# A change to a kernel

A Trainium2 kernel in raw Bass. Each change is traced through the code before it is run; then its result is given, and at the end why.

## The inputs

From the reference program:

~~~python
kernel_name = 'mk_macaron_d1_jaxref_r8_10ee32'
_drawn_inputs = setup_inputs
def setup_inputs(seed: int=0):
    np.random.seed(seed)
    _w = jnp.asarray
    def _L0_attn_setup():
        import jax, jax.numpy as jnp
        import numpy as np
        HEADS = 16
        DIM_HEAD = 64
        B, T, C = (4, 256, 128)
        def apply_rope(x):
            d = x.shape[-1]
            seq_len = x.shape[1]
            inv_freq = 1.0 / 10000.0 ** (jnp.arange(0, d, 2, dtype=jnp.float32) / d)
            pos = jnp.arange(seq_len, dtype=jnp.float32)
            ang = pos[:, None] * inv_freq[None, :]
            sin = jnp.sin(ang)[None]
            cos = jnp.cos(ang)[None]
            x1, x2 = (x[..., 0::2], x[..., 1::2])
            rot = jnp.stack([x1 * cos - x2 * sin, x1 * sin + x2 * cos], axis=-1)
            return rot.reshape(x.shape)
        key = jax.random.key(seed)
        ks = jax.random.split(key, 6)
        inner = HEADS * DIM_HEAD
        w = 0.02
        return {'x': jax.random.normal(ks[0], (B, T, C), dtype=jnp.float32), 'Wq': jax.random.normal(ks[1], (C, inner), dtype=jnp.float32) * w, 'Wk': jax.random.normal(ks[2], (C, inner), dtype=jnp.float32) * w, 'Wv': jax.random.normal(ks[3], (C, inner), dtype=jnp.float32) * w, 'Wo': jax.random.normal(ks[4], (inner, C), dtype=jnp.float32) * w, 'bo': jnp.zeros((C,), dtype=jnp.float32)}
    _L0_attn_in = _L0_attn_setup()
    def _L0_ffn_setup():
        import jax, jax.numpy as jnp
        import numpy as np
        B, S, D = (4, 256, 128)
        E, F = (8, 512)
        key = jax.random.key(seed)
        ks = jax.random.split(key, 5)
        x = jax.random.normal(ks[0], (B, S, D), dtype=jnp.float32)
        switch_w = jax.random.normal(ks[1], (D, E), dtype=jnp.float32) * D ** (-0.5)
        switch_b = jnp.zeros((E,), dtype=jnp.float32)
        w1 = jax.random.normal(ks[2], (E, D, F), dtype=jnp.float32) * D ** (-0.5)
        b1 = jnp.zeros((E, F), dtype=jnp.float32)
        w2 = jax.random.normal(ks[3], (E, F, D), dtype=jnp.float32) * F ** (-0.5)
        b2 = jnp.zeros((E, D), dtype=jnp.float32)
        return {'x': x, 'switch_w': switch_w, 'switch_b': switch_b, 'w1': w1, 'b1': b1, 'w2': w2, 'b2': b2}
    _L0_ffn_in = _L0_ffn_setup()
    _d = {'L0_attn_x': _L0_attn_in['x'], 'L0_attn_Wq': _L0_attn_in['Wq'], 'L0_attn_Wk': _L0_attn_in['Wk'], 'L0_attn_Wv': _L0_attn_in['Wv'], 'L0_attn_Wo': _L0_attn_in['Wo'], 'L0_attn_bo': _L0_attn_in['bo'], 'L0_ffn_switch_w': _L0_ffn_in['switch_w'], 'L0_ffn_switch_b': _L0_ffn_in['switch_b'], 'L0_ffn_w1': _L0_ffn_in['w1'], 'L0_ffn_b1': _L0_ffn_in['b1'], 'L0_ffn_w2': _L0_ffn_in['w2'], 'L0_ffn_b2': _L0_ffn_in['b2']}
    _x0 = _d['L0_attn_x']
    _d['L0_attn_x'] = jax.random.normal(jax.random.fold_in(jax.random.key(seed), 1), (8, 512, 128), dtype=_x0.dtype)
    del _x0
    return _d
def setup_inputs(seed=0):
    import zlib
    import numpy as np
    out = dict(_drawn_inputs(seed))
    spreads = {'L0_attn_bo': (0.0, 0.1),
     'L0_ffn_switch_b': (0.0, 0.1),
     'L0_ffn_b1': (0.0, 0.297),
     'L0_ffn_b2': (0.0, 0.1)}
    factors = {'L0_attn_Wq': 8.0, 'L0_attn_Wk': 8.0, 'L0_attn_Wv': 3.143, 'L0_attn_Wo': 2.935}
    for name, (base, spread) in spreads.items():
        noise = np.random.default_rng([zlib.crc32(name.encode()), seed]).standard_normal(out[name].shape)
        drawn = base * np.exp(spread * noise) if base else spread * noise
        out[name] = jnp.asarray(drawn.astype(out[name].dtype))
    for name, factor in factors.items():
        out[name] = (out[name] * factor).astype(out[name].dtype)
    return out
~~~

## The kernel

This version passes the check below. Parts that the changes do not touch are left out, as marked.

~~~python
from contextlib import ExitStack
import numpy as np
import concourse.bass as bass
from concourse import mybir
B, T, D = 8, 512, 128
TILE = 128
NJ = T // TILE
N = B * T
HEADS, DH = 16, 64
PAIRS = HEADS // 2
EX, F = 8, 512
FC = F // 128
RING = 8
SLOTS = -(-(N // TILE + EX - 1) // RING) * RING
REGION = N + TILE
SPARE = SLOTS - N // TILE
# ... lines 17 to 22 stand in the diff
NG = 2 * len(SUPER)
def macaron_kernel(nc, x, wq, wk, wv, wo, bo, sw, sb_, w1, b1, w2, b2,
                   c_ident, c_mask, c_upper, c_rope, c_small, c_slots, out):
    f32, f32r, bf16, i32 = mybir.dt.float32, mybir.dt.float32r, mybir.dt.bfloat16, mybir.dt.int32
    ALU, ACT, AX = mybir.AluOpType, mybir.ActivationFunctionType, mybir.AxisListType
    ds = bass.ds
    ctx = ExitStack()
    with ctx:
        def sb(name, shape, dt=f32):
            return ctx.enter_context(nc.sbuf_tensor(name, shape, dt))
        def sem(name):
            return ctx.enter_context(nc.semaphore(name))
        region = nc.dram_tensor("routed_rows", [ROWS, ROW], f32).ap()
        x1 = nc.dram_tensor("x_after_ffn1", [N, D], f32).ap()
        ident = sb("ident", [128, 128])
# ... lines 38 to 42 left out
        rope = sb("rope", [128, 4, T])
        small = sb("small", [128, 2, NJ, EX])
        sbias = sb("sbias", [128, NJ, EX])
        slot_c = sb("slot_c", [1, SLOTS + SLOTS * EX + EX * EX + EX * 32])
        tokens = sb("tokens", [128, N // TILE], i32)
        bo_bc = sb("bo_bc", [128, D])
        swt = sb("swt", [128, EX])
        w1s = sb("w1s", [128, 2, EX * F], f32r)
        w2s = sb("w2s", [128, EX, FC, D])
        b1s = sb("b1s", [2, EX * F], f32r)
        b2s = sb("b2s", [2, EX * D], f32r)
# ... lines 54 to 64 stand in the diff
        var = sb("var", [128, NJ])
        rstd = sb("rstd", [128, NJ])
        mhalf = sb("mhalf", [128, NJ])
        xT = sb("xT", [128, T])
# ... lines 69 to 74 left out
        first = sb("first", [128, NJ])
        oh = sb("oh", [128, NJ, EX])
        ohb = sb("ohb", [128, NJ, EX], bf16)
        ohsum = sb("ohsum", [128, EX])
        cum = sb("cum", [128, EX])
# ... lines 80 to 86 stand in the diff
        ends = sb("ends", [1, EX])
        skip = sb("skip", [1, EX])
# ... lines 89 to 93 left out
        QT = [sb(f"qT{i}", [128, T]) for i in range(2)]
        KT = [sb(f"kT{i}", [128, T]) for i in range(2)]
        cosq, sinq, cosk, sink = [sb(n, [128, T]) for n in ("x_cosq", "x_sinq", "x_cosk", "x_sink")]
        P = [sb(f"P{i}", [128, 512]) for i in range(3)]
        ge, ge2 = [P[i][0:1, 0:SLOTS * EX].rearrange("p (s e) -> p s e", e=EX) for i in range(2)]
        cmp32 = P[2][0:1, 0:EX * 32].rearrange("p (e s) -> p e s", s=32)
        PT = [sb(f"PT{i}", [128, 512]) for i in range(2)]
        V = [sb(f"V{i}", [128, NJ, 128]) for i in range(2)]
        O = [sb(f"O{i}", [128, NJ, 2, DH]) for i in range(2)]
# ... lines 103 to 108 stand in the diff
        flatV = [t[:, :, :].rearrange("p j d -> p (j d)") for t in V]
        flatO = [t[:, :, :, :].rearrange("p j h d -> p (j h d)") for t in O]
        XS = [t[:, 0:ROW] for t in (*QT, *KT, sinq, cosk, *flatV)]
# ... lines 112 to 115 left out
        OUT = [OT[:, 128 * i:128 * i + 128] for i in range(4)]
# ... lines 117 to 137 stand in the diff
            "proj_q", "proj_k", "proj_v", "q_read", "k_read", "v_read", "q_parts", "k_parts", "q_roped", "k_roped")]
        s_S, s_max, s_exp, s_T, s_pt, s_av, s_norm, s_ot, s_ote, s_wo, s_x2, s_bo = [sem("a_" + n) for n in (
            "scores", "max", "exp", "PT", "PT_out", "AV", "norm", "OT", "OT_out", "wo", "x2", "bo")]
        def wait(e, s, v):
            if not isinstance(v, int) or v > 0:
                e.wait_ge(s, v)
        def wait_here(e, s, v):
            wait(e, s, v)
            e.sem_inc(tick, 1)
# ... lines 147 to 150 left out
        for w, dst, k in ((wq, wqk, 0), (wk, wqk, 2), (wv, wvs, 0)):
            for h in range(2):
                cols = slice(512 * h, 512 * h + 512)
                chunks.append((w[:, cols], dst[:, k, cols], dst[:, k + 1, cols]))
# ... lines 155 to 176 stand in the diff
            last.then_inc(done, 1)
        def act_xT(e, n, bankT):
            e.wait_ge(r_t, n + 1)
            wait(e, r_lg, n)
            nc.scalar.activation(xT[:, :], bankT[:, :], ACT.Copy).then_inc(r_xt, 1)
        def pe_logits(e, n, bankL):
            e.wait_ge(r_xt, n + 1)
            for j in range(NJ):
                last = nc.tensor.matmul(bankL[:, EX * j:EX * j + EX], xT[:, 128 * j:128 * j + 128], swt[:, :],
                                        start=True, stop=True)
            last.then_inc(r_lg, 1)
        def dve_route(e, n, bankL):
# ... lines 189 to 205 left out
            V_.tensor_copy(cumb[:, :], cum[:, :]).then_inc(r_oh, 1)
        def act_exp(e, n):
            e.wait_ge(r_d, n + 1)
            nc.scalar.activation(lexp[:, :, :], ldiff[:, :, :], ACT.Exp).then_inc(r_ex, 1)
        def pe_rank(e, n, bankR):
            e.wait_ge(r_oh, n + 1)
            R = bankR[:, 0:NJ * EX]
            nc.tensor.matmul(R, onesb[:, :], cumb[:, :].unsqueeze(1).broadcast_to([128, NJ, EX]), start=True, stop=False)
            for j in range(NJ - 1):
                nc.tensor.matmul(bankR[:, EX * (j + 1):NJ * EX], onesb[:, :],
                                 ohb[:, j:j + 1, :].broadcast_to([128, NJ - 1 - j, EX]), start=False, stop=False)
            nc.tensor.matmul(R, upperb[:, :], ohb[:, :, :], start=False, stop=True).then_inc(r_rk, 1)
# ... lines 218 to 224 stand in the diff
            V_.tensor_tensor(cum[:, :], cum[:, :], ohsum[:, :], ALU.add)
            V_.drain()
            V_.tensor_reduce(posf[:, :], rk[:, :, :], AX.X, ALU.add)
            e.wait_ge(r_ex, n + 1)
# ... lines 229 to 234 left out
            V_.tensor_copy(pos[par][:, :], posf[:, :]).then_inc(r_pos, 1)
        def pool_scatter(e, n, par):
            wait_here(e, r_pos, n + 1)
            for j in range(NJ):
                nc.gpsimd.indirect_dma_start(region, bass.IndirectOffsetOnAxis(ap=pos[par][:, j:j + 1], axis=0),
                                             PL[par][:, j, :], None).then_inc(r_sc[par], 16)
# ... lines 241 to 243 left out
        def dve_table(e, k):
# ... lines 245 to 273 left out
            V_.tensor_tensor(sl_r[:, :], sl_r[:, :], jota, ALU.add)
            V_.tensor_copy(slot_expert[:, :], sl_e[:, :])
            V_.drain()
# ... lines 277 to 283 stand in the diff
                e.dma_start(region[ds(row, TILE), :], pad[:, :]).then_inc(r_pad, 16)
        def stepped(engine, step, lag):
            for j in range(RING):
# ... lines 287 to 292 left out
        def tile_at(j, lo=0):
            return not isinstance(j, int) or lo <= j < SLOTS
        def uses(k, j, ring):
            return j // ring + (k * (SLOTS // ring) + 1)
        def expert_of(engine, j):
            return engine.value_load(slot_expert[0:1, ds(j, 1)], min_val=0, max_val=EX - 1)
        def experts_sp(e, k):
            e.wait_ge(r_pad, 16 * EX * (k + 1))
            if k == 0:
                e.wait_ge(spare_st, 16 * SPARE)
            def step(j, s):
                wait_here(e, e_o, k * SLOTS + j - (RING - 1))
                row = nc.sync.value_load(slot_row[0:1, ds(j, 1)], min_val=0, max_val=ROWS - TILE)
                e.dma_start(XS[s], region[ds(row, TILE), :]).then_inc(e_ld[s], 16)
            stepped(nc.sync, step, 0)
        def experts_pe(e, k):
            J = k * SLOTS
            def tx(j, s):
# ... lines 311 to 318 stand in the diff
                hi, lo = w1s[:, 0, ds(ex * F, F)], w1s[:, 1, ds(ex * F, F)]
# ... lines 320 to 322 left out
                nc.tensor.matmul(bS[s][:, :], onesr[:, :], b1s[:, ds(ex * F, F)], start=False, stop=True).then_inc(e_h, 1)
            def hidden_T(j, s):
                e.wait_ge(e_g, J + j + 1)
                wait(e, e_ge, J + j - 1)
                for c in range(FC):
# ... lines 328 to 335 stand in the diff
                    nc.tensor.matmul(bY[:, 0:D], GT[s % 4][:, 128 * c:128 * c + 128],
# ... lines 337 to 351 stand in the diff
            def split(j, s):
                e.wait_ge(e_tx, J + j + 1)
                wait(e, e_h, J + j - 1)
                nc.vector.tensor_copy(XH[s % 2][:, :], bJ[:, 0:128])
                nc.vector.drain()
                nc.vector.tensor_tensor(XL[s % 2][:, :], bJ[:, 0:128], XH[s % 2][:, :], ALU.subtract).then_inc(e_xs, 1)
            def last(j, s):
# ... lines 359 to 362 left out
                nc.vector.scalar_tensor_tensor(OUT[s % 4], bY[:, 0:D], XS[s][:, GATE:GATE + 1], XS[s][:, XX:XX + D],
                                               ALU.mult, ALU.add).then_inc(e_o, 1)
# ... lines 365 to 406 left out
        def idx(b, p):
            return b * PAIRS + p
# ... lines 409 to 415 stand in the diff
            nc.tensor.matmul(bJ[:, :], W[:, o, :], xTb[:, 1, :], start=False, stop=False)
            nc.tensor.matmul(bJ[:, :], W[:, o + 1, :], xTb[:, 0, :], start=False, stop=True)\
                .then_inc(s_pq if which == "q" else s_pk, 1)
        def pe_proj_v(pair):
            hi, lo = wvs[:, 0, ds(pair * 128, 128)], wvs[:, 1, ds(pair * 128, 128)]
            for j in range(NJ):
                o_, c = bJ[:, 128 * j:128 * j + 128], slice(128 * j, 128 * j + 128)
                nc.tensor.matmul(o_, xTb[:, 0, c], hi, start=True, stop=False)
                nc.tensor.matmul(o_, xTb[:, 0, c], lo, start=False, stop=False)
                last = nc.tensor.matmul(o_, xTb[:, 1, c], hi, start=False, stop=True)
            last.then_inc(s_pv, 1)
        def pe_scores(e, i, par, g):
# ... lines 428 to 433 left out
            S = bS[g % 3]
# ... lines 435 to 440 left out
        def pe_PT(e, i, g):
# ... lines 442 to 445 left out
            for c in range(w):
                last = nc.tensor.transpose(bT[g % 2][:, 128 * c:128 * c + 128], P[g % 3][:, 128 * c:128 * c + 128], ident[:, :])
            last.then_inc(s_T, 1)
        def pe_AV(e, i, par, g):
            G_ = i * NG + g
            e.wait_ge(s_pt, G_ + 1)
            if g == 0:
                e.wait_ge(s_vr, i + 1)
                wait(e, s_norm, i)
            hh = g // 3
            for qt, c0, nb in SUPER[g % 3]:
                u = 4 * hh + qt
                for kb in range(nb):
                    last = nc.tensor.matmul(bO[:, DH * u:DH * u + DH], PT[g % 2][:, c0 + 128 * kb:c0 + 128 * kb + 128],
                                            V[par][:, kb, DH * hh:DH * hh + DH], start=(kb == 0), stop=(kb == nb - 1))
            last.then_inc(s_av, 1)
        def pe_OT(e, i, par):
            e.wait_ge(s_norm, i + 1)
            e.wait_ge(s_vr, i + 2)
            for j in range(NJ):
                last = nc.tensor.transpose(bJ[:, 128 * j:128 * j + 128], O[par][:, j, :, :].rearrange("p h d -> p (h d)"), ident[:, :])
            last.then_inc(s_ot, 1)
        def pe_Wo(e, i, pair, batch, final):
            e.wait_ge(s_ote, i + 1)
            first_ = isinstance(pair, int) and pair == 0
            if first_:
                wait(e, s_x2, batch)
            for j in range(NJ):
                last = nc.tensor.matmul(bY[:, 128 * j:128 * j + 128], OT[:, 128 * j:128 * j + 128],
# ... lines 475 to 530 stand in the diff
            pe_proj_v(0)
            pe_scores(e, 0, 0, 0)
            pe_scores(e, 0, 0, 1)
            attention(nc.tensor, body)
# ... lines 535 to 541 stand in the diff
            e.wait_ge(r_oh, B + 8)
            pe_rank(e, B + 7, bJ)
        def dve_max(e, i, par, g):
            e.wait_ge(s_S, i * NG + g + 1)
            for qt, c0, nb in SUPER[g % 3]:
                u = 4 * (g // 3) + qt
                last = nc.vector.tensor_reduce(nmax[par][:, u:u + 1], bS[g % 3][:, c0:c0 + 128 * nb], AX.X, ALU.max, negate=True)
            last.then_inc(s_max, 1)
        swap = [c ^ 1 for c in range(32)]
        def dve_rope(e, n, which):
            done, free, read, parts = (s_pq, s_qt, s_qr, s_qv) if which == "q" else (s_pk, s_kt, s_kr, s_kv)
            C_, S_, o = (cosq, sinq, 0) if which == "q" else (cosk, sink, 2)
            e.wait_ge(done, n + 1)
            wait(e, free, n)
            nc.vector.tensor_tensor(C_[:, :], bJ[:, :], rope[:, o, :], ALU.mult)
            nc.vector.stream_shuffle(S_[:, :], bJ[:, :], mask=swap).then_inc(read, 1)
            e.wait_ge(read, n + 1)
            nc.vector.tensor_tensor(S_[:, :], S_[:, :], rope[:, o + 1, :], ALU.mult).then_inc(parts, 1)
        def dve_x2(e, b1_):
            e.wait_ge(s_wo, b1_ * PAIRS)
            e.wait_ge(s_bo, b1_)
# ... lines 563 to 569 stand in the diff
                nc.vector.reciprocal(rinv[:, :], rsum[par][:, :])
# ... lines 571 to 575 left out
            def body(b, p, s, peeled):
# ... lines 577 to 607 stand in the diff
            def exps(i, par, g):
                G_ = i * NG + g
                e.wait_ge(s_max, G_ + 1)
                wait(e, s_T, G_ - 2)
                for qt, c0, nb in SUPER[g % 3]:
                    u = 4 * (g // 3) + qt
                    last = nc.scalar.activation(P[g % 3][:, c0:c0 + 128 * nb], bS[g % 3][:, c0:c0 + 128 * nb], ACT.Exp,
                                                bias=nmax[par][:, u:u + 1], accum_out=rsum[par][:, u:u + 1])
                last.then_inc(s_exp, 1)
            def pt_out(i, g):
                G_ = i * NG + g
                e.wait_ge(s_T, G_ + 1)
                wait(e, s_av, G_ - 1)
                w = 128 * sum(nb for _, _, nb in SUPER[g % 3])
                nc.scalar.activation(PT[g % 2][:, 0:w], bT[g % 2][:, 0:w], ACT.Copy).then_inc(s_pt, 1)
            def v_out(n, par):
                e.wait_ge(s_pv, n + 1)
                wait(e, s_av, (n - 1) * NG)
                nc.scalar.activation(V[par][:, :, :], bJ[:, :].rearrange("p (j d) -> p j d", j=NJ), ACT.Copy).then_inc(s_vr, 1)
            def ot_out(i):
# ... lines 628 to 654 stand in the diff
            ot_out(B * PAIRS - 1)
            act_xT(e, B + 7, bJ)
            act_exp(e, B + 7)
        def pool_attention(e):
            def add(n, par, which):
                parts, done, dst, C_, S_ = (s_qv, s_qt, QT, cosq, sinq) if which == "q" else (s_kv, s_kt, KT, cosk, sink)
# ... lines 661 to 741 stand in the diff
        @block.scalar
        def _(act):
# ... lines 744 to 749 left out
            def high(c):
                act.wait_ge(raw_ld[c % 2], 16 * (c // 2 + 1))
                nc.scalar.activation(chunks[c][1], raw[c % 2][:, :], ACT.Copy).then_inc(raw_hi, 1)
                if c + 1 >= 2 and c + 1 < NCH:
                    act.wait_ge(raw_lo, c)
                    act.dma_start(raw[(c + 1) % 2][:, :], chunks[c + 1][0]).then_inc(raw_ld[(c + 1) % 2], 16)
            act.wait_ge(w2_ld, 64)
            nc.scalar.activation(bias_hl[:, 0, :], bias_raw[:, :], ACT.Copy).then_inc(bias_hi, 1)
            high(0)
            for b in range(B):
                act_xT(act, b, bJ)
                act_exp(act, b)
                if b < NCH - 1:
                    high(b + 1)
            for c in range(B + 1, NCH):
# ... lines 765 to 773 stand in the diff
            all_meet(act, 3)
        @block.gpsimd
        def _(pool):
# ... lines 777 to 783 left out
            nc.gpsimd.dma_start(identb[:, :], c_ident).then_inc(bias_ld, 16)
# ... lines 785 to 792 left out
                nc.gpsimd.dma_start(b2s[r:r + 1, :].rearrange("o (a c) -> o a c", c=8).bitcast(f32), bias_hl[:, r, 32:40].bitcast(f32)).then_inc(bias_ld, 16)
# ... lines 794 to 811 stand in the diff
            all_meet(pool, 3)
# ... lines 813 to 839 stand in the diff
            all_meet(dve, 2)
            experts_dve(dve, 1)
# ... lines 842 to 854 stand in the diff
            pe.wait_ge(r_tab, 1)
            pe.wait_ge(raw_lo, EX)
# ... lines 857 to 867 stand in the diff
            all_meet(pe, 2)
# ... lines 869 to 872 left out
def _constants():
# ... lines 874 to 880 left out
    rope = np.stack([cos * scale, sin * scale, cos, sin], 1).astype(f)
    e = np.arange(EX, dtype=f)
    small = np.zeros((128, 2, NJ, EX), f)
# ... lines 884 to 913 left out
~~~

## The check

Each version is built for the chip and then run in the instruction-level simulator with its race detector on. The run must end, and the outputs must be finite and agree with the reference within bounds. A version can fail by a data race, a semaphore race, a deadlock, NaN or inf, wrong values, a read of memory that it has not written, or a refusal by the build. The simulator fills memory that was never written with NaN and refuses most reads of bytes that still belong to an earlier tile.

## Change 1, to the kernel above

~~~diff
--- before.py
+++ after.py
@@ -17,6 +17,7 @@
 ROWS = EX * REGION + SPARE * TILE
 XN, XX, GATE, TOK, ROW = 0, D, 2 * D, 2 * D + 1, 2 * D + 2
 NOWHERE = 1 << 20
+NPL = 4
 EPS = 1e-5
 MASKED = -1e30
 SUPER = [[(3, 0, 4)], [(0, 0, 1), (2, 128, 3)], [(1, 0, 2)]]
@@ -54,11 +55,10 @@
         wqk = sb("wqk", [128, 4, HEADS * DH], f32r)
         wvs = sb("wvs", [128, 2, HEADS * DH], f32r)
         wos = sb("wos", [128, PAIRS, D])
-        xnT = sb("xnT", [128, 2, N], f32r)
         raw = [sb(f"raw{i}", [128, 512]) for i in range(2)]
         bias_hl = sb("bias_hl", [128, 2, 40], f32r)
         bias_raw = sb("bias_raw", [128, 40])
-        PL = [sb(f"payload{i}", [128, NJ, ROW]) for i in range(2)]
+        PL = [sb(f"payload{i}", [128, NJ, ROW]) for i in range(NPL)]
         pad = sb("pad", [128, ROW])
         stats = sb("stats", [128, NJ, 6])
         mv = sb("mv", [128, NJ, 2])
@@ -80,7 +80,7 @@
         cumb = sb("cumb", [128, EX], bf16)
         rk = sb("rk", [128, NJ, EX])
         posf = sb("posf", [128, NJ])
-        pos = [sb(f"pos{i}", [128, NJ], i32) for i in range(2)]
+        pos = [sb(f"pos{i}", [128, NJ], i32) for i in range(NPL)]
         cnt = sb("cnt", [1, EX])
         tiles_e = sb("tiles_e", [1, EX])
         tri = sb("tri", [1, EX, EX])
@@ -103,6 +103,7 @@
         OT = sb("OT", [128, T])
         WS = [sb(f"WS{i}", [128, 4, 128], f32r) for i in range(2)]
         xTb = sb("xTb", [128, 2, T], f32r)
+        xTn = sb("xTn", [128, 2, T], f32r)
         nmax = [sb(f"nmax{i}", [128, 8]) for i in range(2)]
         rsum = [sb(f"rsum{i}", [128, 8]) for i in range(2)]
         rinv = sb("rinv", [128, 8])
@@ -117,21 +118,22 @@
         out_tok = [sb(f"out_tok{i}", [128, 1], i32) for i in range(4)]
         bank = [ctx.enter_context(nc.psum_tensor(f"bank{i}", [128, 512], f32)) for i in range(8)]
         bS, bT, bJ, bO, bY = bank[0:3], bank[3:5], bank[5], bank[6], bank[7]
-        c_ld, raw_ld0, raw_ld1, raw_hi, raw_lo = [sem(n) for n in (
-            "consts_loaded", "raw_loaded0", "raw_loaded1", "raw_high", "raw_low")]
+        c_ld, c_ld2, raw_ld0, raw_ld1, raw_hi, raw_lo = [sem(n) for n in (
+            "consts_loaded", "late_consts_loaded", "raw_loaded0", "raw_loaded1", "raw_high", "raw_low")]
         raw_ld = [raw_ld0, raw_ld1]
         prep, bias_hi, bias_lo, bias_ld, w2_ld = [sem(n) for n in (
             "prep", "bias_high", "bias_low", "bias_rows", "w2_loaded")]
         spare_st = sem("spare_rows_stored")
-        x_ld = [sem("x_loaded0"), sem("x_loaded1")]
-        r_sc = [sem("rows_scattered0"), sem("rows_scattered1")]
-        r_var, r_rstd, r_xn, r_t, r_xt, r_lg, r_d, r_ex, r_oh, r_rk, r_pos, r_cnt, r_tab, r_pad = [sem("router_" + n) for n in (
-            "var", "rstd", "normed", "transposed", "xT", "logits", "diff", "exp", "onehot", "rank", "pos", "counts", "table", "padded")]
+        x_ld = [sem(f"x_loaded{i}") for i in range(NPL)]
+        r_sc = [sem(f"rows_scattered{i}") for i in range(NPL)]
+        r_var, r_rstd, r_xn, r_t, r_xt, r_lg, r_d, r_ex, r_oh, r_rk, r_rkr, r_pos, r_cnt, r_tab, r_pad = [sem("router_" + n) for n in (
+            "var", "rstd", "normed", "transposed", "xT", "logits", "diff", "exp", "onehot", "rank", "rank_read", "pos", "counts", "table", "padded")]
         e_ld = [sem(f"tile_loaded{i}") for i in range(RING)]
         e_sc = [sem(f"tile_scattered{i}") for i in range(4)]
         e_tx, e_xs, e_h, e_g, e_gt, e_ge, e_y, e_o = [sem("expert_" + n) for n in (
             "xT", "xsplit", "hidden", "gelu", "hiddenT", "hiddenT_out", "y", "out")]
-        l_t, l_hi, l_lo = [sem("ln_" + n) for n in ("transposed", "high", "low")]
+        l_var, l_rstd, l_xn, l_t, l_hi, l_lo = [sem("ln_" + n) for n in (
+            "var", "rstd", "normed", "transposed", "high", "low")]
         ws_ld = [sem("ws_loaded0"), sem("ws_loaded1")]
         xb_ld, tick, phase = sem("xTb_loaded"), sem("tick"), sem("phase")
         s_pq, s_pk, s_pv, s_qr, s_kr, s_vr, s_qv, s_kv, s_qt, s_kt = [sem("a_" + n) for n in (
@@ -155,22 +157,24 @@
         NCH = len(chunks)
         def xrows(src, b):
             return src.rearrange("(b j p) d -> b p j d", p=TILE, j=NJ)[ds(b, 1)].rearrange("o p j d -> p (o j) d")
-        def pool_rstd(e, m):
-            e.wait_ge(r_var, m + 1)
-            nc.gpsimd.tensor_tensor(rstd[:, :], var[:, :], mhalf[:, :], ALU.pow).then_inc(r_rstd, 1)
-        def dve_norm(e, m, par):
+        for_router, for_attention = (r_var, r_rstd, r_xn), (l_var, l_rstd, l_xn)
+        def pool_rstd(e, m, use):
+            e.wait_ge(use[0], m + 1)
+            nc.gpsimd.tensor_tensor(rstd[:, :], var[:, :], mhalf[:, :], ALU.pow).then_inc(use[1], 1)
+        def dve_stats(par, use):
             for j in range(NJ):
                 nc.vector.bn_stats(stats[:, j, :], PL[par][:, j, XX:XX + D])
             nc.vector.drain()
             for j in range(NJ):
                 nc.vector.bn_aggr(mv[:, j, :], stats[:, j, :])
             nc.vector.drain()
-            nc.vector.tensor_scalar(var[:, :], mv[:, :, 1], EPS, None, ALU.add).then_inc(r_var, 1)
-            e.wait_ge(r_rstd, m + 1)
+            nc.vector.tensor_scalar(var[:, :], mv[:, :, 1], EPS, None, ALU.add).then_inc(use[0], 1)
+        def dve_norm(e, m, par, use):
+            e.wait_ge(use[1], m + 1)
             for j in range(NJ):
                 last = nc.vector.tensor_scalar(PL[par][:, j, XN:XN + D], PL[par][:, j, XX:XX + D],
                                                mv[:, j, 0:1], rstd[:, j:j + 1], ALU.subtract, ALU.mult)
-            last.then_inc(r_xn, 1)
+            last.then_inc(use[2], 1)
         def pe_norm_T(par, bankT, done):
             for j in range(NJ):
                 last = nc.tensor.transpose(bankT[:, 128 * j:128 * j + 128], PL[par][:, j, XN:XN + D], ident[:, :])
@@ -218,7 +222,8 @@
         def dve_position(e, n, b, par, bankR):
             V_ = nc.vector
             e.wait_ge(r_rk, n + 1)
-            V_.tensor_tensor(rk[:, :, :], bankR[:, 0:NJ * EX].rearrange("p (j e) -> p j e", j=NJ), small[:, 1], ALU.add)
+            V_.tensor_tensor(rk[:, :, :], bankR[:, 0:NJ * EX].rearrange("p (j e) -> p j e", j=NJ), small[:, 1], ALU.add)\
+                .then_inc(r_rkr, 1)
             V_.tensor_reduce(ohsum[:, :], oh[:, :, :].rearrange("p j e -> p e j"), AX.X, ALU.add)
             V_.drain()
             V_.tensor_tensor(rk[:, :, :], rk[:, :, :], oh[:, :, :], ALU.mult)
@@ -277,7 +282,7 @@
             V_.tensor_copy(slot_row[:, :], sl_r[:, :]).then_inc(r_tab, 1)
         def sp_pads(e, k, scattered):
             e.wait_ge(r_tab, k + 1)
-            for par in range(2):
+            for par in range(NPL):
                 wait(e, r_sc[par], scattered[par])
             for x_ in range(EX):
                 row = nc.sync.value_load(pad_row[0:1, x_:x_ + 1], min_val=0, max_val=EX * REGION - TILE)
@@ -311,8 +316,7 @@
                 e.wait_ge(e_ld[s], 16 * uses(k, j, RING))
                 wait(e, e_xs, J + j)
                 nc.tensor.transpose(bJ[:, 0:128], XS[s][:, XN:XN + D], ident[:, :]).then_inc(e_tx, 1)
-            def hidden(j, s):
-                ex = expert_of(nc.tensor, j)
+            def hidden(j, s, ex):
                 e.wait_ge(e_xs, J + j + 1)
                 wait(e, e_g, J + j - 1)
                 s = s % 2
@@ -328,8 +332,7 @@
                     last = nc.tensor.transpose(bT[s % 2][:, 128 * c:128 * c + 128], G[s % 4][:, 128 * c:128 * c + 128],
                                                ident[:, :])
                 last.then_inc(e_gt, 1)
-            def down(j, s):
-                ex = expert_of(nc.tensor, j)
+            def down(j, s, ex):
                 e.wait_ge(e_ge, J + j + 1)
                 wait(e, e_o, J + j)
                 for c in range(FC):
@@ -337,15 +340,21 @@
                                      w2s[:, ds(ex, 1), c, :].rearrange("p o d -> p (o d)"), start=(c == 0), stop=False)
                 nc.tensor.matmul(bY[:, 0:D], onesr[:, :], b2s[:, ds(ex * D, D)], start=False, stop=True).then_inc(e_y, 1)
             tx(0, 0)
+            ahead = {}
             def step(j, s):
+                ex = expert_of(nc.tensor, j) if s == 0 and tile_at(j) else ahead.get("hidden")
                 if not isinstance(j, int) or j + 1 < SLOTS:
                     tx(j + 1, (s + 1) % RING)
                 if tile_at(j):
-                    hidden(j, s)
+                    hidden(j, s, ex)
+                if s < RING - 1 and tile_at(j + 1):
+                    ahead["hidden"] = expert_of(nc.tensor, j + 1)
+                if tile_at(j - 2):
+                    ex = expert_of(nc.tensor, j - 2)
                 if tile_at(j - 1):
                     hidden_T(j - 1, (s - 1) % RING)
                 if tile_at(j - 2):
-                    down(j - 2, (s - 2) % RING)
+                    down(j - 2, (s - 2) % RING, ex)
             stepped(nc.tensor, step, 2)
         def experts_dve(e, k):
             J = k * SLOTS
@@ -409,7 +418,7 @@
         def pe_proj(e, n, which, par, xbatch):
             if which == "q":
                 e.wait_ge(ws_ld[par], (n - par) * 8 + 16)
-                e.wait_ge(xb_ld, xbatch * 16)
+                e.wait_ge(xb_ld, (xbatch + 1) * 16)
             o = 0 if which == "q" else 2
             W = WS[par]
             nc.tensor.matmul(bJ[:, :], W[:, o, :], xTb[:, 0, :], start=True, stop=False)
@@ -475,56 +484,70 @@
                                         wos[:, ds(pair, 1), :].rearrange("p o d -> p (o d)"),
                                         start=(first_ and j == 0), stop=final, skip_group_check=True)
             last.then_inc(s_wo, 1)
+        def pe_prepare(e, m):
+            e.wait_ge(l_xn, m + 1)
+            pe_norm_T(1, bJ, l_t)
         def pe_attention(e):
             def body(b, p, s, peeled):
                 i = idx(b, p)
                 n = i + 1
                 par, npar = s, 1 - s
-                started = not (isinstance(b, int) and peeled and s == 0)
-                after = peeled and not isinstance(b, int)
+                first = isinstance(b, int) and peeled and s == 0
+                router = peeled and s == 1 and not isinstance(b, int)
                 pe_scores(e, i, par, 2)
                 pe_PT(e, i, 0)
-                if started:
-                    pe_OT(e, i - 1, npar)
+                if peeled and s == 1:
+                    e.wait_ge(l_lo, b + 2)
+                elif first:
+                    e.wait_ge(s_vr, 1)
+                else:
+                    e.wait_ge(s_ote, i)
+                pe_proj(e, n, "q", npar, b + (p + 1) // PAIRS)
                 pe_scores(e, i, par, 3)
                 pe_PT(e, i, 1)
                 pe_AV(e, i, par, 0)
-                if started:
-                    if s == 0:
-                        if after:
-                            pe_Wo(e, i - 1, PAIRS - 1, b, True)
-                        else:
-                            pe_Wo(e, i - 1, p - 1, b, False)
-                    else:
-                        pe_Wo(e, i - 1, 0 if peeled else p - 1, b, False)
-                if after and s == 1:
-                    pe_rank(e, b + 7, bJ)
-                    e.wait_ge(r_pos, b + 8)
-                pe_proj(e, n, "q", npar, (b + (p + 1) // PAIRS) + 1)
+                e.wait_ge(s_qr, n + 1)
+                pe_proj(e, n, "k", npar, None)
                 pe_scores(e, i, par, 4)
                 pe_PT(e, i, 2)
                 pe_AV(e, i, par, 1)
-                e.wait_ge(s_qr, n + 1)
-                pe_proj(e, n, "k", npar, None)
+                e.wait_ge(s_kr, n + 1)
+                pe_proj_v((p + 1) % PAIRS)
                 pe_scores(e, i, par, 5)
+                if not first:
+                    pe_OT(e, i - 1, npar)
                 pe_PT(e, i, 3)
                 pe_AV(e, i, par, 2)
-                e.wait_ge(s_kr, n + 1)
-                if after and s == 0:
-                    e.wait_ge(r_xn, 8 + 8 + b)
+                if router:
+                    e.wait_ge(r_xn, b + 8)
+                    e.wait_ge(s_ote, i)
                     pe_norm_T(0, bJ, r_t)
                 pe_scores(e, n, npar, 0)
                 pe_PT(e, i, 4)
                 pe_AV(e, i, par, 3)
-                if after and s == 0:
+                if router:
                     pe_logits(e, b + 7, bJ)
-                    e.wait_ge(r_oh, b + 8)
+                if peeled and s == 0:
+                    if not first:
+                        e.wait_ge(s_ote, i)
+                    else:
+                        e.wait_ge(s_vr, n + 1)
+                    pe_prepare(e, b + 1)
                 pe_scores(e, n, npar, 1)
                 pe_PT(e, i, 5)
                 pe_AV(e, i, par, 4)
-                pe_proj_v((p + 1) % PAIRS)
+                if not first:
+                    if peeled and s == 0:
+                        pe_Wo(e, i - 1, PAIRS - 1, b, True)
+                    else:
+                        pe_Wo(e, i - 1, 0 if peeled else p - 1, b, False)
                 pe_AV(e, i, par, 5)
-            pe_proj(e, 0, "q", 0, 1)
+                if router:
+                    pe_rank(e, b + 7, bJ)
+                    wait_here(e, r_rkr, b + 8)
+            pe_prepare(e, 0)
+            e.wait_ge(l_lo, 1)
+            pe_proj(e, 0, "q", 0, 0)
             e.wait_ge(s_qr, 1)
             pe_proj(e, 0, "k", 0, None)
             e.wait_ge(s_kr, 1)
@@ -535,7 +558,7 @@
             i = B * PAIRS - 1
             pe_OT(e, i, 1)
             pe_Wo(e, i, PAIRS - 1, B, True)
-            e.wait_ge(r_xn, 8 + 8 + B)
+            e.wait_ge(r_xn, 8 + B)
             e.wait_ge(s_ote, i + 1)
             pe_norm_T(0, bJ, r_t)
             pe_logits(e, B + 7, bJ)
@@ -563,7 +586,10 @@
             x_ = PL[0][:, :, XX:XX + D]
             nc.vector.tensor_tensor(x_, bY[:, :].rearrange("p (j d) -> p j d", j=NJ), x_, ALU.add).then_inc(s_x2, 1)
             nc.vector.drain()
-            dve_norm(e, 15 + b1_, 0)
+            dve_stats(0, for_router)
+        def dve_low(e, m):
+            e.wait_ge(l_hi, m + 1)
+            nc.vector.tensor_tensor(xTn[:, 1, :], bJ[:, :], xTn[:, 0, :], ALU.subtract).then_inc(l_lo, 1)
         def dve_attention(e):
             def norm(i, par):
                 e.wait_ge(s_av, i * NG + NG)
@@ -577,31 +603,43 @@
                 i = idx(b, p)
                 n = i + 1
                 par, npar = s, 1 - s
-                after = peeled and not isinstance(b, int)
-                if after and s == 1:
-                    dve_max(e, i, par, 2)
-                    dve_max(e, i, par, 3)
-                    dve_position(e, b + 7, b - 1, 0, bJ)
-                else:
-                    dve_max(e, i, par, 2)
-                    dve_max(e, i, par, 3)
+                prepare = peeled and s == 0
+                router = peeled and s == 1 and not isinstance(b, int)
+                dve_max(e, i, par, 2)
                 dve_rope(e, n, "q")
+                dve_max(e, i, par, 3)
+                dve_rope(e, n, "k")
+                if prepare:
+                    e.wait_ge(x_ld[1], (b + 2) * 16 + 32)
+                    dve_stats(1, for_attention)
+                if router:
+                    dve_x2(e, b)
                 dve_max(e, i, par, 4)
-                dve_rope(e, n, "k")
-                if after and s == 0:
-                    dve_x2(e, b)
+                if prepare:
+                    dve_norm(e, b + 1, 1, for_attention)
+                if router:
+                    dve_norm(e, b + 7, 0, for_router)
                 dve_max(e, i, par, 5)
                 dve_max(e, n, npar, 0)
-                if after and s == 0:
+                if prepare:
+                    dve_low(e, b + 1)
+                dve_max(e, n, npar, 1)
+                if router:
                     dve_route(e, b + 7, bJ)
-                dve_max(e, n, npar, 1)
                 norm(i, par)
+                if router:
+                    dve_position(e, b + 7, b - 1, 0, bJ)
+            e.wait_ge(x_ld[1], 48)
+            dve_stats(1, for_attention)
+            dve_norm(e, 0, 1, for_attention)
+            dve_low(e, 0)
             dve_rope(e, 0, "q")
             dve_rope(e, 0, "k")
             dve_max(e, 0, 0, 0)
             dve_max(e, 0, 0, 1)
             attention(nc.vector, body)
             dve_x2(e, B)
+            dve_norm(e, B + 7, 0, for_router)
             dve_route(e, B + 7, bJ)
             dve_position(e, B + 7, B - 1, 0, bJ)
         def act_attention(e):
@@ -628,27 +666,33 @@
                 e.wait_ge(s_ot, i + 1)
                 wait(e, s_wo, i)
                 nc.scalar.activation(OT[:, :], bJ[:, :], ACT.Copy).then_inc(s_ote, 1)
+            def high_(m):
+                e.wait_ge(l_t, m + 1)
+                wait(e, xb_ld, m * 16)
+                nc.scalar.activation(xTn[:, 0, :], bJ[:, :], ACT.Copy).then_inc(l_hi, 1)
             def body(b, p, s, peeled):
                 i = idx(b, p)
                 n = i + 1
                 par, npar = s, 1 - s
-                started = not (isinstance(b, int) and peeled and s == 0)
-                after = peeled and not isinstance(b, int)
-                exps(i, par, 1)
-                pt_out(i, 0)
-                if started:
-                    ot_out(i - 1)
-                for g in range(1, NG):
+                first = isinstance(b, int) and peeled and s == 0
+                router = peeled and s == 1 and not isinstance(b, int)
+                for g in range(NG):
                     if g < NG - 1:
                         exps(i, par, g + 1)
                     else:
                         exps(n, npar, 0)
+                    if g == 4 and router:
+                        act_xT(e, b + 7, bJ)
                     pt_out(i, g)
-                    if after and s == 0 and g == 3:
-                        act_xT(e, b + 7, bJ)
-                    if after and s == 1 and g == 1:
-                        act_exp(e, b + 7)
-                v_out(n, npar)
+                    if g == 2:
+                        v_out(n, npar)
+                    if g == 3 and not first:
+                        ot_out(i - 1)
+                    if g == 4 and peeled and s == 0:
+                        high_(b + 1)
+                if router:
+                    act_exp(e, b + 7)
+            high_(0)
             v_out(0, 0)
             exps(0, 0, 0)
             attention(nc.scalar, body)
@@ -661,81 +705,88 @@
                 e.wait_ge(parts, n + 1)
                 wait(e, s_S, (n - 1) * NG)
                 nc.gpsimd.tensor_tensor(dst[par][:, :], C_[:, :], S_[:, :], ALU.add).then_inc(done, 1)
+            def bias(b):
+                e.wait_ge(x_ld[0], b * 16 + 48)
+                for j in range(NJ):
+                    last = nc.gpsimd.tensor_tensor(PL[0][:, j, XX:XX + D], PL[0][:, j, XX:XX + D], bo_bc[:, :], ALU.add)
+                last.then_inc(s_bo, 1)
             def body(b, p, s, peeled):
                 i = idx(b, p)
+                router = peeled and s == 1 and not isinstance(b, int)
                 add(i + 1, 1 - s, "q")
                 add(i + 1, 1 - s, "k")
-                if peeled and s == 0 and not isinstance(b, int):
-                    pool_rstd(e, b + 15)
-                if peeled and s == 1:
+                if peeled and s == 0:
+                    pool_rstd(e, b + 1, for_attention)
                     if not isinstance(b, int):
-                        pool_scatter(e, b + 7, 0)
-                    e.wait_ge(x_ld[0], 16 * (8 + 1) + b * 16)
-                    for j in range(NJ):
-                        last = nc.gpsimd.tensor_tensor(PL[0][:, j, XX:XX + D], PL[0][:, j, XX:XX + D], bo_bc[:, :], ALU.add)
-                    last.then_inc(s_bo, 1)
+                        bias(b - 1)
+                if router:
+                    pool_rstd(e, b + 7, for_router)
+                    pool_scatter(e, b + 7, 0)
+            pool_rstd(e, 0, for_attention)
             add(0, 0, "q")
             add(0, 0, "k")
             attention(nc.gpsimd, body)
-            pool_rstd(e, B + 15)
+            bias(B - 1)
+            pool_rstd(e, B + 7, for_router)
             pool_scatter(e, B + 7, 0)
         def sp_attention(e):
             def load_w(n, par, pair):
                 wait_here(e, s_pk, n - 1)
                 e.dma_start(WS[par][:, :, :].bitcast(f32), wqk[:, :, ds(pair * 128, 128)].bitcast(f32)).then_inc(ws_ld[par], 16)
-            def load_x(b):
-                e.dma_start(xTb[:, :, :].bitcast(f32), xnT[:, :, ds(b * T, T)].bitcast(f32)).then_inc(xb_ld, 16)
-            e.wait_ge(l_hi, B)
-            e.wait_ge(l_lo, B)
+            def next_x(m):
+                wait_here(e, s_pv, m * PAIRS)
+                wait_here(e, l_lo, m + 1)
+                e.dma_start(xTb[:, :, :].bitcast(f32), xTn[:, :, :].bitcast(f32)).then_inc(xb_ld, 16)
+            def tokens_of(m, batch):
+                wait_here(e, l_t, m)
+                e.dma_start(PL[1][:, :, XX:XX + D], xrows(x1, batch)).then_inc(x_ld[1], 16)
+            tokens_of(0, 0)
             load_w(0, 0, 0)
             load_w(1, 1, 1)
-            load_x(0)
-            def payload(b):
-                wait_here(e, r_sc[0], 64 * 4 + b * 64)
+            next_x(0)
+            def residual(b):
+                wait_here(e, r_sc[0], b * 64 + 128)
                 e.dma_start(PL[0][:, :, XX:XX + D], xrows(x1, b)).then_inc(x_ld[0], 16)
             def batch(b):
-                for s in range(2):
-                    load_w(idx(b, s + 2), s, s + 2)
-                payload(b)
-                with nc.sync.Fori(1, PAIRS // 2 - 1) as k:
+                tokens_of(b + 1, (b + 1) % B)
+                with nc.sync.Fori(0, PAIRS // 2 - 1) as k:
                     for s in range(2):
                         load_w(idx(b, k * 2 + s + 2), s, k * 2 + s + 2)
+                residual(b)
                 for s in range(2):
                     load_w(idx(b, PAIRS + s), s, s)
-                wait_here(e, s_pv, b * PAIRS + PAIRS)
+                next_x(b + 1)
             batch(0)
             with nc.sync.Fori(1, B) as b:
-                load_x(b)
                 batch(b)
-            load_x(0)
         block = ctx.enter_context(nc.Block())
         @block.sync
         def _(sp):
-            for dst, src in ((ident, c_ident), (rope, c_rope), (small, c_small)):
+            def tokens_in(b):
+                par = b % NPL
+                if b >= NPL:
+                    sp.wait_ge(r_sc[par], 64 * (b // NPL))
+                sp.dma_start(PL[par][:, :, XX:XX + D], xrows(x, b)).then_inc(x_ld[par], 16)
+            tokens_in(0)
+            for dst, src in ((ident, c_ident), (small, c_small), (swt, sw),
+                             (sbias, sb_.rearrange("(o j e) -> o j e", o=1, j=1).broadcast_to([128, NJ, EX]))):
                 sp.dma_start(dst[:], src).then_inc(c_ld, 16)
-            sp.dma_start(slot_c[:, :], c_slots).then_inc(c_ld, 16)
-            sp.dma_start(swt[:, :], sw).then_inc(c_ld, 16)
-            sp.dma_start(bo_bc[:, :], bo.rearrange("(o d) -> o d", o=1).broadcast_to([128, D])).then_inc(c_ld, 16)
-            sp.dma_start(sbias[:, :, :], sb_.rearrange("(o j e) -> o j e", o=1, j=1).broadcast_to([128, NJ, EX])).then_inc(c_ld, 16)
-            for b in range(B):
-                par = b % 2
-                if b >= 2:
-                    sp.wait_ge(r_sc[par], 64 * (b // 2))
-                sp.dma_start(PL[par][:, :, XX:XX + D], xrows(x, b)).then_inc(x_ld[par], 16)
+            for b in range(1, NPL):
+                tokens_in(b)
+            for dst, src in ((slot_c, c_slots), (bo_bc, bo.rearrange("(o d) -> o d", o=1).broadcast_to([128, D])),
+                             (rope, c_rope)):
+                sp.dma_start(dst[:], src).then_inc(c_ld2, 16)
+            for b in range(NPL, B):
+                tokens_in(b)
             sp.wait_ge(prep, 1)
             for s_ in range(SPARE):
                 r0 = EX * REGION + s_ * TILE
                 sp.dma_start(region[r0:r0 + TILE, :], pad[:, :]).then_inc(spare_st, 16)
-            sp_pads(sp, 0, [256, 256])
+            sp_pads(sp, 0, [128] * NPL)
             experts_sp(sp, 0)
             all_meet(sp, 1)
-            for b in range(B):
-                par = b % 2
-                if b >= 2:
-                    sp.wait_ge(l_t, b - 1)
-                sp.dma_start(PL[par][:, :, XX:XX + D], xrows(x1, b)).then_inc(x_ld[par], 16)
             sp_attention(sp)
-            sp_pads(sp, 1, [64 * 4 + 64 * B, 256])
+            sp_pads(sp, 1, [128 + 64 * B, 128, 128, 128])
             all_meet(sp, 2)
             experts_sp(sp, 1)
             all_meet(sp, 3)
@@ -765,9 +816,6 @@
                 high(c)
             experts_act(act, 0)
             all_meet(act, 1)
-            for b in range(B):
-                act.wait_ge(l_t, b + 1)
-                nc.scalar.activation(xnT[:, 0, b * T:(b + 1) * T], bT[b % 2][:, :], ACT.Copy).then_inc(l_hi, 1)
             act_attention(act)
             all_meet(act, 2)
             experts_act(act, 1)
@@ -794,18 +842,17 @@
             def low(c):
                 pool.wait_ge(raw_hi, c + 1)
                 nc.gpsimd.tensor_tensor(chunks[c][2], raw[c % 2][:, :], chunks[c][1], ALU.subtract).then_inc(raw_lo, 1)
-            pool_rstd(pool, 0)
+            pool_rstd(pool, 0, for_router)
             for b in range(B):
                 if b + 1 < B:
-                    pool_rstd(pool, b + 1)
+                    pool_rstd(pool, b + 1, for_router)
                 low(b)
-                pool_scatter(pool, b, b % 2)
+                pool_scatter(pool, b, b % NPL)
             for c in range(B, NCH):
                 low(c)
             experts_pool(pool, 0, x1)
             all_meet(pool, 1)
-            for b in range(B):
-                pool_rstd(pool, B + b)
+            pool.wait_ge(c_ld2, 48)
             pool_attention(pool)
             all_meet(pool, 2)
             experts_pool(pool, 1, out)
@@ -813,27 +860,26 @@
         @block.vector
         def _(dve):
             nc.vector.memset(cum[:, :], 0.0)
-            dve.wait_ge(c_ld, 112)
+            dve.wait_ge(c_ld, 64)
             dve.wait_ge(prep, 1)
             dve.wait_ge(x_ld[0], 16)
-            dve_norm(dve, 0, 0)
+            dve_stats(0, for_router)
+            dve_norm(dve, 0, 0, for_router)
             for b in range(B):
                 if b + 1 < B:
-                    dve.wait_ge(x_ld[(b + 1) % 2], 16 * ((b + 1) // 2 + 1))
-                    dve_norm(dve, b + 1, (b + 1) % 2)
+                    par = (b + 1) % NPL
+                    dve.wait_ge(x_ld[par], 16 * ((b + 1) // NPL + 1))
+                    dve_stats(par, for_router)
                 dve_route(dve, b, bY)
-                dve_position(dve, b, b, b % 2, bO)
+                if b + 1 < B:
+                    dve_norm(dve, b + 1, par, for_router)
+                dve_position(dve, b, b, b % NPL, bO)
+            dve.wait_ge(c_ld2, 48)
             dve.drain()
             dve_table(dve, 0)
             experts_dve(dve, 0)
             all_meet(dve, 1)
             nc.vector.memset(cum[:, :], 0.0)
-            for b in range(B):
-                dve.wait_ge(x_ld[b % 2], 16 * (4 + b // 2 + 1))
-                dve_norm(dve, B + b, b % 2)
-                dve.wait_ge(l_hi, b + 1)
-                nc.vector.tensor_tensor(xnT[:, 1, b * T:(b + 1) * T], bT[b % 2][:, :], xnT[:, 0, b * T:(b + 1) * T],
-                                        ALU.subtract).then_inc(l_lo, 1)
             dve_attention(dve)
             dve.drain()
             dve_table(dve, 1)
@@ -842,13 +888,13 @@
             all_meet(dve, 3)
         @block.tensor
         def _(pe):
-            pe.wait_ge(c_ld, 112)
+            pe.wait_ge(c_ld, 64)
             pe.wait_ge(bias_ld, 112)
             pe.wait_ge(prep, 1)
             for b in range(B):
                 pe.wait_ge(r_xn, b + 1)
                 wait(pe, r_xt, b)
-                pe_norm_T(b % 2, bJ, r_t)
+                pe_norm_T(b % NPL, bJ, r_t)
                 pe_logits(pe, b, bY)
                 pe_rank(pe, b, bO)
             pe_counts(pe, 0)
@@ -857,11 +903,6 @@
             pe.wait_ge(w2_ld, 64)
             experts_pe(pe, 0)
             all_meet(pe, 1)
-            for b in range(B):
-                pe.wait_ge(r_xn, B + b + 1)
-                wait(pe, l_lo, b - 1)
-                pe_norm_T(b % 2, bT[b % 2], l_t)
-            pe.wait_ge(l_lo, B)
             pe.wait_ge(raw_lo, NCH)
             pe_attention(pe)
             pe_counts(pe, 1)
~~~

### Trace

1. Hunks in order.
- NPL=4. xnT is removed, PL and pos go from 2 to 4 buffers, xTn is added.
- c_ld splits into c_ld/c_ld2. x_ld and r_sc become lists of four. r_rkr and l_var, l_rstd, l_xn are added.
- dve_norm splits into dve_stats and dve_norm, parametrised by semaphores.
- dve_position increments r_rkr. sp_pads loops over four counters.
- experts_pe loads expert registers earlier.
- pe_proj waits `(xbatch + 1) * 16`.
- The PE attention body is reordered: proj q, k and v, OT, Wo and router work, all through bJ (bank 5) and bY. DVE, ACT, Pool and SP bodies are reordered to match.
- Startup loads are reordered. The separate layer-norm loops of all engines between phases are removed.

2. Space. xnT frees 2·4096·4 = 32768 B per partition. Two more PL cost 2·4·258·4 = 8256 B, xTn 4096 B, two pos 32 B. The sum falls by about 20 KiB.

3. Router phase one: does stats(b+1) overwrite mv before norm(b) has read it? On DVE norm(b) comes first, then the bn_stats of b+1 and `nc.vector.drain()`, and only then bn_aggr writes mv. The new rstd is written by Pool after `use[0]`, which is incremented behind those drains. The drains close it.

4. PL reuse with four slots. Batch 4 goes to slot 0 after `sp.wait_ge(r_sc[par], 64 * (b // NPL))` = 64, the four scatters of batch 0. Each slot is scattered twice, 128, and sp_pads receives `[128] * NPL`. x_ld[0] ends phase one at 32. DVE waits 16 for b=0..3 and 32 for b=4..7. These counts agree.

5. Startup constants. c_ld gets ident, small, swt, sbias: 4·16 = 64, matching both waits. slot_c, bo_bc and rope count 48 on c_ld2. DVE waits 48 before dve_table and Pool waits 48 before bias. Each late constant has its wait before its first read.

6. Expert registers: is `ahead["hidden"]` the right expert? At s=0 a fresh load of j is made. At s<7, j+1 is loaded and used as the next step's ex, whose s is one higher. After hidden, ex is replaced by the expert of j-2 for down. At s=7 nothing is carried and the next s=0 reloads. The printed lines are consistent, while `stepped` itself is not printed.

7. Attention loads. PL[1]: tokens_of(0) raises x_ld[1] to 48, as the prologue waits. tokens_of(1) gives 64, and body b=0 waits (0+2)·16+32 = 64. PL[0]: residual(b) gives 48+16b, as bias waits. residual(b) waits r_sc[0] ≥ 64b+128, so at b=1 that is the scatter of m=8.

8. xTb: next_x(m) waits s_pv ≥ 8m, i.e. proj_v of the previous batch's last pair, and l_lo ≥ m+1. pe_proj at p=7 waits xb_ld ≥ (b+2)·16. The body p=7 therefore waits for next_x(b+1), which SP issues after load_w for n=8b+9, waiting s_pk ≥ 8b+8. That proj k (n=8b+7) is in body p=6. No cycle appears.

9. The bJ chain in a body, with pair i and n=i+1. PE issues proj q, proj k (after s_qr n+1), proj v (after s_kr n+1), scores 5, then `pe_OT(e, i - 1, npar)`, then the next body's proj q. Each new writer must follow the previous reader.
- proj k follows rope q's shuffle: `e.wait_ge(s_qr, n + 1)`. The first product of rope also reads bJ ahead of the shuffle on the same FIFO engine.
- proj v follows `e.wait_ge(s_kr, n + 1)`.
- The following proj q follows ot_out: `e.wait_ge(s_ote, i)`, where the previous body's OT index is i-2 and its copy is count i-1. This body's wait of s_ote ≥ i therefore needs checking.

10. In body i, ot_out(i-1) is the i-th increment of s_ote if the first body has none: ot_out(0) is in body 1. So before body i's proj q only ot_out(i-2), count i-1, has been issued in earlier bodies, while the wait is for i. Does that hang? In body 1 of batch 0 peeled is true and s=1, so the wait is l_lo ≥ 2. In body 2 (p=2), `e.wait_ge(s_ote, i)` is s_ote ≥ 2. If ot_out(0) is count 1 in body 1, count 2 comes from ot_out(1) in body 2, at g=3. That needs s_ot ≥ 2, from pe_OT(1), which PE issues in body 2 after proj q.

11. Checking the count for an earlier source: the only printed s_ote increment is in `ot_out`. Its call sites are `if g == 3 and not first: ot_out(i - 1)` and the final one. The prologue (`high_(0)`, `v_out(0, 0)`, `exps`) has none. Body 0 is first and has none. So s_ote is 1 when PE reaches body 2, and ACT cannot raise it: `e.wait_ge(s_ot, i + 1)` with argument 1 needs the second pe_OT, which stands behind PE's own wait. PE blocks in program order, so this is a cycle PE → ACT → PE.

12. Is the branch really taken? The branches are `peeled and s == 1`, `first`, else. For p=2, whether unrolled or in a loop, peeled must be false, so the else branch applies. `idx` is `b * PAIRS + p` (its body is not printed, but `B * PAIRS - 1` as the last index and `idx(b, PAIRS + s)` agree). If peeled meant something else, the s=0 peeled body of batch 1 (i=8) would also wait s_ote ≥ 8 before its OT(7), the eighth increment. The other waits confirm the numbering: the prepare step in that body waits s_ote ≥ i after the body's own OT, where i is right.

13. OT against v_out: pe_OT(i-1) waits `e.wait_ge(s_vr, i + 2)`, that is s_vr ≥ i+1 in the body's numbering. v_out(0) is count 1 and v_out(i) is count i+1, issued in the previous body. The v just written is n=i+1, count i+2. ACT's order is exps 3, pt_out 2, v_out, and the printed PE waits ahead of OT reach only pt_out(1). In body 1 PE's transposes into bJ can therefore meet ACT's v_out(2) read: OT(0) waits s_vr ≥ 2, while v_out(2) gives 3. The wait lines at the start of pe_scores are left out; its bank bS[2] needs only exps of group 2. Program order on PE does not order ACT's read. The Trainium skill's PSUM page says engines meeting in one bank and quadrant collide, and that PSUM should be guarded with semaphores.

14. Which comes first? The unordered bJ pair of step 13 occurs in body 1, pair index 1. The blocked wait of step 12 occurs in body 2. A race detector working from semaphore order reports the pair in body 1, before PE stops in body 2. If the schedule happened to separate the two accesses and only actual overlap counted, the hang would follow on every schedule.

15. Other places. The rank results in bJ are guarded by `wait_here(e, r_rkr, b + 8)` (count b+8 after the ninth position for b=1). bY is guarded by s_x2. The r_xn counts for router batch b (b+8) agree.

16. Weighing: two faults, both from the moved OT. One is an unordered PE write over V in bJ in body 1; the other is a wait on s_ote one too high in body 2. The race is met earlier in the run, so a data race is the forecast, with a hang as the alternative.

Verdict before the run: it fails with a data race (chance of passing: 3 in 100).

### Result

The version failed with a data race.

~~~text
PsumBankConflict: PSUM bank conflict (core 0): Activation READ(bank5) and the earlier PE WRITE(bank5) both use PSUM bank 5, partitions 0-31, and nothing orders them: the earlier instruction is PE instruction #821 and engine Activation is only synchronized with PE instructions through #815.
Prior Instruction I-7152 :  PE Matmult out=[dt.float32@bank5_set+384:[[512, 128], [1, 128]]] in=[dt.float32@ident_set:[[128, 128], [1, 128]], dt.float32@O0_set+384:[[512, 128], [1, 128]]] start_tensor_calc=True stop_tensor_calc=True is_transpose=True tile_size=(128, 128) tile_position=(0, 0)  update:S[a_OT]++1
Current Instruction I-1712 : ACT Activation wait:S[a_AV]>=6 out=[dt.float32@V0_set:[[512, 128], [1, 512]]] in=[dt.float32@bank5_set:[[512, 128], [1, 512]], 0, 1, 0] func=ActivationFunctionType.Copy  update:S[a_v_read]++1
~~~

## Trying a fix

Step 13 found it. The prior instruction is PE's last transpose of pe_OT(0), reading O0; the current one, a_AV >= 6 into V0, is v_out(2). PE must wait for s_vr n + 1. Step 12's hang stands too: before proj q, s_ote can only reach i - 1.

~~~diff
--- before.py
+++ after.py
@@ -502,5 +502,5 @@
                     e.wait_ge(s_vr, 1)
                 else:
-                    e.wait_ge(s_ote, i)
+                    e.wait_ge(s_ote, i - 1)
                 pe_proj(e, n, "q", npar, b + (p + 1) // PAIRS)
                 pe_scores(e, i, par, 3)
@@ -516,4 +516,5 @@
                 pe_scores(e, i, par, 5)
                 if not first:
+                    e.wait_ge(s_vr, n + 1)
                     pe_OT(e, i - 1, npar)
                 pe_PT(e, i, 3)
~~~

v_out(n) gives count n + 1 and needs only transposes through group 2, AV 0 and proj v, all ahead of the new wait. The final pe_OT keeps s_vr >= 65, the last count. Before proj q, ot_out(i - 2) has given count i - 1 and was the last bJ reader, apart from router and prepare work with waits of its own. No space is added. The left-out waits and the router batches, not yet simulated, are the risk. Chance of passing: 77 in 100.

The patched version passed the check.

The pass bears out the added V-copy release and shows that the patched run does not stop at body 2; neither hunk was run alone, and the patched version was not run on a chip. It is a cure, and PE gives up starting that OT before the V copy. The forecast's "needs only transposes through group 2, AV 0 and proj v" is false: exps of group 3 comes first and waits for `s_max`.

## Why change 1 failed

Each write of bJ has to follow the release of its last reader; the rule is in the code's data flow, and the check enforces it. Before the change OT ran ahead of its body's `pe_proj_v`, so `e.wait_ge(s_vr, i + 2)` covered the last V produced.

The second rule: a wait may ask only for increments that can come while PE stands at it.

On a chip V0 could receive transposed O0, and the Trainium skill's PSUM page makes an overlapping TensorE write and ScalarE read of one bank and quadrant a hardware error with wrong data.

The trace in hindsight. Step 13 decided it, and step 14 put it ahead of the hang; the run did stop there first.

One remark in step 12 is false: it says that the body of `idx` is not printed, but the kernel prints `return b * PAIRS + p`. The numbering that the step uses is the printed one, so its conclusion does not change.

Steps 10 to 12 named a second fault, and the patched version mends it with `i - 1`. The hang itself was never run: the race stopped the first run, and both mends went in together. That wait repeats one that `pe_Wo` already makes in the body before, so lowering it costs no order.

Step 12 rests on left-out lines for how `attention` peels, step 6 likewise on `stepped`, and step 13 partly on the left-out waits of `pe_scores`; the message settles the last.

To carry over. When a PSUM writer is moved past another producer of the same bank inside a pipelined body, recount each release wait against the new last reader: a threshold right for the old place can be one too low, or one too high, in the new one.
